# A change to a kernel

A Trainium2 kernel in raw Bass. Each change is traced through the code before it is run; then its result is given, and at the end why.

## The inputs

From the reference program:

~~~python
kernel_name = 'mk_adaln_d2_jaxref_r4_88abc0'
~~~

The reference program's inputs, by name, type and shape:

~~~text
L0_attn_hidden_states: float32 [16, 512, 256]
L0_attn_Wq: float32 [256, 256]
L0_attn_Wk: float32 [256, 256]
L0_attn_Wv: float32 [256, 256]
L0_attn_Wlr: float32 [32, 256]
L0_attn_Wg: float32 [256, 256]
L0_attn_Wo: float32 [256, 256]
L0_attn_cq: float32 [256, 4]
L0_attn_ck: float32 [256, 4]
L0_attn_cv: float32 [256, 4]
L0_attn_W_in_init: float32 [1, 4, 16, 16]
L0_attn_W_out_init: float32 [1, 4, 16, 16]
L0_attn_ln_g: float32 [16]
L0_attn_ln_b: float32 [16]
L0_ffn_U1: float32 [256, 64]
L0_ffn_V1: float32 [64, 1024]
L0_ffn_b1: float32 [1024]
L0_ffn_U2: float32 [1024, 64]
L0_ffn_V2: float32 [64, 256]
L0_ffn_b2: float32 [256]
L0_c: float32 [16, 256]
L0_wmod: float32 [256, 1536]
L1_attn_w_attn: float32 [768, 256]
L1_attn_w_proj: float32 [256, 256]
L1_ffn_W_r: float32 [256, 256]
L1_ffn_W_k: float32 [256, 256]
L1_ffn_W_v: float32 [256, 256]
L1_ffn_mu_r: float32 [256]
L1_ffn_mu_k: float32 [256]
L1_c: float32 [16, 256]
L1_wmod: float32 [256, 1536]
~~~

## The kernel

This version passes the check below. Parts that the changes do not touch are left out, as marked.

~~~python
from contextlib import ExitStack
import numpy as np
import concourse.bass as bass
from concourse import mybir
P = 128
BATCH, TOK, DIM = 16, 512, 256
HEADS, HD = 16, 16
KT = DIM // P
TT = TOK // P
INNER, CHUNK, TAPS = 4, 16, 4
D_FF, RANK = 1024, 64
FT = D_FF // P
WINDOW, NGLOB = 64, 4
GROUP_B = P // HEADS
GROUPS = BATCH // GROUP_B
BLOCK = 128
BLOCKS = TOK // BLOCK
CPB = BLOCK // CHUNK
QF = 32
FRAMES = TOK // QF
HF, QTR = FRAMES // 2, FRAMES // 4
KEYS = WINDOW + QF + NGLOB
QUADS = HEADS // 4
ROWS = INNER * CHUNK
PROD = ROWS * HD
BASE_LR = 0.001
EPS = 1e-5
MASKED = -3.0e38
N_MOD = 6
LAYERS = 2
ARENA = 36816
ALU = mybir.AluOpType
ACT = mybir.ActivationFunctionType
AX = mybir.AxisListType
# ... lines 35 to 37 left out
    def __init__(self, sem, names):
        self.sem, self.names, self.marked = sem, list(names), 0
        self.index = {name: k for k, name in enumerate(self.names)}
        assert len(self.index) == len(self.names)
    def mark(self, name):
        assert self.names[self.marked % len(self.names)] == name, (self.names[self.marked % len(self.names)], name)
        self.marked += 1
        return self.sem
    def at(self, n, name):
        return (n + 1) * len(self.names) + self.index[name] + 1
    def before(self, n, name):
        return n * len(self.names) + self.index[name] + 1
QKV = ["q0", "q1", "k0", "k1", "v0", "v1"]
def adaln_two_layers(nc, x, w_in, taps, w_out, ln_g, ln_b, w_in_init, w_out_init, u1, v1, b1, u2, v2, b2,
                     cond, wmod, w_attn, w_proj, w_r, w_k, w_v, mu, ident_c, blocks_c, parity_c, mask_c, out):
    ctx = ExitStack()
    with ctx:
        def sb(name, shape, dt=F32):
            return ctx.enter_context(nc.sbuf_tensor(name, shape, dt))
        def sem(name):
            return ctx.enter_context(nc.semaphore(name))
        psum = ctx.enter_context(nc.psum_tensor("psum", [P, 8, 512], F32))
        bank = [psum[:, i] for i in range(8)]
        def dram(name, shape):
            return nc.dram_tensor(name, shape, F32, kind="Internal").ap()
# ... lines 63 to 78 left out
        ident = sb("ident", [P, P])
        identb = sb("identb", [P, P], BF16)
        mean16 = sb("mean16", [P, P])
        parity = sb("parity", [P, 7])
        mask_sb = sb("mask_sb", [P, 4, KT * KEYS], BF16)
        state0 = sb("state0", [P, 2, ROWS])
        modc = sb("modc", [P, LAYERS * N_MOD * KT, BATCH])
# ... lines 86 to 88 left out
        def carve(*shape):
            size = int(np.prod(shape))
            ap = arena[:, top[0]:top[0] + size]
            top[0] += size
            assert top[0] <= ARENA, top[0]
            if len(shape) == 2:
                ap = ap.rearrange("p (a b) -> p a b", a=shape[0])
            if len(shape) == 3:
                ap = ap.rearrange("p (a b c) -> p a b c", a=shape[0], b=shape[1])
            return ap
# ... lines 99 to 101 left out
        g_raw = carve(2 * LAYERS * DIM)
        g_sign = carve(2 * LAYERS * DIM)
        g_size = carve(2 * LAYERS * DIM)
        top[0] = 0
        a_x = carve(TT, DIM)
        a_xhat = carve(TT, DIM)
        a_stat = carve(TT, 6)
        a_mv = carve(TT, 2)
        a_std = carve(TT)
        a_rstd = carve(TT)
        a_modb = carve(2 * KT)
        a_h = carve(KT, TOK)
        a_acc = carve(6, TOK)
        a_gate = carve(KT, TOK)
        a_lr = carve(TOK)
        top[0] = 0
        scan_keep = carve(PROD)
        k_blk, q_blk, v_blk = (carve(HD, BLOCK) for _ in range(3))
        lr_blk = carve(2, BLOCK)
        o_blk = carve(HD, BLOCK)
        sq_blk = carve(2, HD, BLOCK)
        norm, rnorm, nsq = carve(2, BLOCK), carve(2, BLOCK), carve(2, BLOCK)
        lr_abs, lr_exp, lr_ln, lr_fin = (carve(2, BLOCK) for _ in range(4))
        t_dve, t_kv, t_g, t_b2, t_q, t_o, run = (carve(PROD) for _ in range(7))
        t_q8, t_q4, t_q2, t_o2 = carve(PROD // 2), carve(PROD // 4), carve(PROD // 8), carve(PROD // 2)
        win, win1, wout2, wout, d_in, d_out = (carve(ROWS) for _ in range(6))
        s_a, e_k, e_p, p_out1, k_hat, s_b, e_b, p_in1, s_q, e_q, q_hat = (carve(ROWS) for _ in range(11))
        s_2, e_2, p_2 = (carve(2 * INNER, CHUNK) for _ in range(3))
        m_k, z_k, r_k, rl_k, m_q, z_q, r_q = (carve(CHUNK) for _ in range(7))
        m_p, z_p, r_p, rl_p, m_b, z_b, r_b, rl_b = (carve(INNER) for _ in range(8))
        m_2, z_2, r_2, rl_2 = (carve(2 * INNER) for _ in range(4))
        top[0] = 0
        SLOTS = range(2)
        c_x = [carve(TT, DIM) for _ in SLOTS]
        c_xy = [carve(TT * DIM) for _ in SLOTS]
        c_xhat = [t.rearrange("p (a b) -> p a b", a=TT) for t in c_xy]
        c_y = [t.rearrange("p (t k q) -> p t k q", t=TT, k=KT) for t in c_xy]
        c_stat = [carve(TT, 6) for _ in SLOTS]
        c_mv = [carve(TT, 2) for _ in SLOTS]
        c_std = [carve(TT) for _ in SLOTS]
        c_rstd = [carve(TT) for _ in SLOTS]
        c_modb = [carve(3, 2 * KT) for _ in SLOTS]
        c_pick = [carve(P) for _ in SLOTS]
        c_h = [carve(KT, TOK + 1) for _ in SLOTS]
        c_vt = c_xhat
        c_wo = [carve(KT, DIM) for _ in SLOTS]
        c_wp = [carve(KT, DIM) for _ in SLOTS]
        c_wv = [carve(KT, DIM) for _ in SLOTS]
        c_v2 = [carve(DIM) for _ in SLOTS]
        c_soft = [carve(2, 4, KEYS) for _ in SLOTS]
        c_max, c_sum, c_rec = ([carve(4) for _ in SLOTS] for _ in range(3))
        c_pt = [carve(4 * P) for _ in SLOTS]
        c_yeven = [carve(KT * QTR, QF) for _ in SLOTS]
        base = top[0]
        c_o, c_gate, c_osq, c_ostd = ([carve(KT, TOK) for _ in SLOTS] for _ in range(4))
        top[0] = base
        c_pq = [carve(2, TOK) for _ in SLOTS]
        c_p, c_qr = [t[:, 0] for t in c_pq], [t[:, 1] for t in c_pq]
        c_one = [t[RANK:RANK + 1] for t in c_pq]
        c_f = [carve(3, TOK) for _ in SLOTS]
        top[0] = base
        c_qb = [carve(KT, FRAMES, 4 * QF) for _ in SLOTS]
        c_k = [carve(KT, FRAMES, KEYS) for _ in SLOTS]
        c_v = [carve(FRAMES, DIM) for _ in SLOTS]
        top[0] = base
        c_d = [carve(KT, TOK) for _ in SLOTS]
        c_xr = [carve(KT, TOK) for _ in SLOTS]
        c_xk = [carve(KT, TOK) for _ in SLOTS]
        c_r = [carve(TT, DIM) for _ in SLOTS]
        c_kk = [carve(KT, TOK) for _ in SLOTS]
        c_rv = [carve(TT, DIM) for _ in SLOTS]
        held = sem("held")
        def hold(eng):
            eng.sem_inc(held, 1)
        cond_loaded, wmod_loaded = sem("cond_loaded"), sem("wmod_loaded")
        consts_loaded = sem("consts_loaded")
        weights_loaded = sem("weights_loaded")
        su_act = Steps(sem("su_act"), ["silu", "modc", "raw0", "raw1"])
        su_pe = Steps(sem("su_pe"), ["mod", "gate0", "gate1"])
        su_dve = Steps(sem("su_dve"), ["identb", "plus1", "plus2", "plus3", "plus4", "tap", "side", "sign", "size", "gates"])
        x_loaded = sem("x_loaded")
        a_stored = {t: sem(f"stored_{t}") for t in QKV + ["g0", "g1", "lr"]}
        ln_dve = Steps(sem("ln_dve"), [f"st{t}" for t in range(TT)] + [f"ag{t}" for t in range(TT)] + ["rec"]
                       + [f"xh{t}" for t in range(TT)])
        ln_act = Steps(sem("ln_act"), ["modb", "std", "h0", "h1"])
        ln_pe = Steps(sem("ln_pe"), ["t0", "t1"])
        pr_pe = Steps(sem("pr_pe"), QKV + ["g0", "g1", "lr"])
        pr_act = Steps(sem("pr_act"), ["tap0", "tap1", "tap2", "silu0", "tap3", "silu1", "tap4", "silu2", "tap5",
                                       "silu3", "g0", "silu4", "g1", "silu5", "lr"])
        pr_dve = Steps(sem("pr_dve"), [f"c{t}{j}" for t in range(6) for j in (1, 2, 3)])
        blk_loaded = sem("blk_loaded")
        o_stored = sem("o_stored")
        scan_ready = Steps(sem("scan_ready"), ["ones", "zeros"])
        st_dve = Steps(sem("st_dve"), ["in", "out"])
        bl_act = Steps(sem("bl_act"), ["sq_q", "sq_k", "abs", "sqrt", "exp", "ln"])
        bl_dve = Steps(sem("bl_dve"), ["n_q", "n_k", "rec", "k", "lr"])
        bl_pool = Steps(sem("bl_pool"), ["q"])
        re_act = Steps(sem("re_act"), ["ek", "ep", "eb", "eq", "e2"])
        re_pool = Steps(sem("re_pool"), ["sq_mul", "sq8", "sq4", "sq2", "sq1", "g1", "b2", "g2", "o_mul", "o2", "o1"])
        re_dve = Steps(sem("re_dve"), [
            "a0_mul", "a0", "kmax", "ksub", "pmax", "psub", "ksum", "krec", "klr", "kh", "kv", "psum", "prec", "plr",
            "p1", "carry", "run", "b1_mul", "b1", "bmax", "bsub", "qmax", "qsub", "d_out1", "wout2", "bsum", "brec",
            "blr", "pin", "d1_mul", "d1", "win1", "a1_mul", "a1", "b2", "max2", "sub2", "qsum", "qrec", "qh",
            "sum2", "rec2", "lr2", "p2", "d2_mul", "d2", "win", "d_out2", "wout"])
        c_ready = sem("c_ready")
        c_loaded = [sem(f"c_loaded{s}") for s in SLOTS]
        out_stored = [sem(f"out_stored{s}") for s in SLOTS]
        FRAMED = 3 * TT + 1
        v_framed = [sem(f"v_framed{s}") for s in SLOTS]
        ATT = [(f, s) for f in range(FRAMES) for s in SLOTS]
        TURNED, Y_BANKS = 2, (3, 6, 7)
        def y_bank(s, quarter):
            return bank[Y_BANKS[(len(SLOTS) * quarter + s) % len(Y_BANKS)]]
        def ends_quarter(f):
            return f % QTR == QTR - 1
        ln_names = lambda i, s: [f"st{i}{s}{t}" for t in range(TT)] + [f"ag{i}{s}{t}" for t in range(TT)]
        xh_names = lambda i, s: [f"rec{i}{s}"] + [f"xh{i}{s}{t}" for t in range(TT)]
        def each(*fs):
            return [n for s in SLOTS for f in fs for n in f(s)]
        def att_pe():
            names = []
            for t in range(len(ATT) + 3):
                names += [f"{what}{s}{f}" for what, lag in (("s", 0), ("t", 2), ("pv", 3)) if 0 <= t - lag < len(ATT)
                          for f, s in [ATT[t - lag]]]
            return names
        def att_act():
            names = []
            for t in range(len(ATT) + 5):
                names += [f"{what}{s}{f}" for what, lag in (("exp", 0), ("pt", 2)) if 0 <= t - lag < len(ATT) for f, s in [ATT[t - lag]]]
                if 0 <= t - 4 < len(ATT) and ends_quarter(ATT[t - 4][0]):
                    names.append(f"ye{ATT[t - 4][1]}{ATT[t - 4][0] // QTR}")
            return names
        def att_dve():
            names = []
            for t in range(len(ATT) + 6):
                for what, lag in (("max", 0), ("sub", 0), ("sum", 1), ("arec", 1)):
                    if 0 <= t - lag < len(ATT):
                        names.append(f"{what}{ATT[t - lag][1]}{ATT[t - lag][0]}")
                if 0 <= t - 5 < len(ATT) and ends_quarter(ATT[t - 5][0]):
                    names.append(f"y{ATT[t - 5][1]}{ATT[t - 5][0] // QTR}")
            return names
        c_dve = Steps(sem("c_dve"),
            each(lambda s: [f"pick{s}", f"modb{s}"])
            + each(lambda s: [f"wo{s}", f"v2{s}", f"wp{s}", f"wv{s}"])
            + each(lambda s: [f"oc{s}{k}" for k in range(KT)])
            + each(lambda s: [f"on{s}", f"og{s}", f"oz{s}"])
            + each(lambda s: [f"x1{s}0", f"x1{s}1"] + ln_names(1, s)) + each(lambda s: xh_names(1, s))
            + each(lambda s: [f"x2{s}0", f"x2{s}1"] + ln_names(2, s)) + each(lambda s: xh_names(2, s))
            + each(lambda s: [f"vt{s}1"]) + each(lambda s: [f"qb{s}1{j}" for j in range(4)])
            + each(lambda s: [f"ks{s}{g}" for g in range(4)]) + att_dve()
            + each(lambda s: [f"x3{s}0", f"x3{s}1"] + ln_names(3, s)) + each(lambda s: xh_names(3, s))
            + each(lambda s: [f"{m}{s}{k}" for k in range(KT) for m in ("xr", "xk")])
            + each(lambda s: [f"rv{s}0", f"rv{s}1"]))
        c_act = Steps(sem("c_act"),
            each(lambda s: [f"osq{s}{k}" for k in range(KT)]) + each(lambda s: [f"oln{s}{k}" for k in range(KT)])
            + each(lambda s: [f"orstd{s}"])
            + each(lambda s: [f"std1{s}"]) + each(lambda s: [f"h1{s}{k}" for k in range(KT)])
            + each(lambda s: [f"p{s}"]) + [f"gelu{s}{f}" for f in range(FT) for s in SLOTS] + each(lambda s: [f"qr{s}"])
            + each(lambda s: [f"std2{s}"]) + each(lambda s: [f"h2{s}{k}" for k in range(KT)])
            + each(lambda s: [f"vt{s}0"]) + each(lambda s: [f"qb{s}0{j}" for j in range(4)])
            + each(lambda s: [f"ks{s}{g}" for g in range(4)]) + att_act()
            + each(lambda s: [f"std3{s}"]) + each(lambda s: [f"h3{s}{k}" for k in range(KT)])
            + each(lambda s: [f"r{s}0", f"r{s}1", f"kk{s}0", f"kk{s}1"]))
        def ffn_pe():
            names = [f"v1{s}{f}" for s in SLOTS for f in range(3)]
            for f in range(FT):
                for s in SLOTS:
                    names.append(f"u2{s}{f}")
                    if f + 3 < FT:
                        names.append(f"v1{s}{f + 3}")
            return names
        c_pe = Steps(sem("c_pe"),
            each(lambda s: [f"gb{s}0", f"gb{s}1", f"mean{s}0", f"mean{s}1"])
            + each(lambda s: [f"var{s}0", f"var{s}1"]) + each(lambda s: [f"wo{s}0", f"wo{s}1"])
            + each(lambda s: [f"turn1{s}0", f"turn1{s}1"]) + each(lambda s: [f"u1{s}"]) + ffn_pe()
            + each(lambda s: [f"v2{s}0", f"v2{s}1"]) + each(lambda s: [f"turn2{s}0", f"turn2{s}1"])
            + each(lambda s: [f"vt{s}0", f"vt{s}1"]) + each(lambda s: [f"q{s}0", f"q{s}1"])
            + each(lambda s: [f"k{s}0", f"k{s}1"]) + att_pe()
            + each(lambda s: [f"wp{s}0", f"wp{s}1"]) + each(lambda s: [f"turn3{s}0", f"turn3{s}1"])
            + each(lambda s: [f"r{s}0", f"r{s}1", f"kk{s}0", f"kk{s}1"]) + each(lambda s: [f"vv{s}0", f"vv{s}1"]))
        c_pool = Steps(sem("c_pool"),
            each(lambda s: [f"one{s}"]) + each(lambda s: [f"pad{s}{j}" for j in range(4)])
            + [f"prob{s}{f}" for f, s in ATT]
            + each(lambda s: [f"d{s}"]) + each(lambda s: [f"kk{s}0", f"kk{s}1"]) + each(lambda s: [f"x4{s}0", f"x4{s}1"]))
        block = ctx.enter_context(nc.Block())
        def phase_a_done(eng):
            eng.wait_ge(pr_act.sem, pr_act.before(BATCH, "lr"))
            eng.wait_ge(pr_dve.sem, pr_dve.before(BATCH, "c53"))
            eng.wait_ge(pr_pe.sem, pr_pe.before(BATCH, "lr"))
            for s in a_stored.values():
                eng.wait_ge(s, 16 * BATCH)
        NBLK = GROUPS * BLOCKS
        @block.sync
        def _(sp):
            sp.dma_start(cond_sb, cond.rearrange("l (k p) b -> p l k b", p=P)).then_inc(cond_loaded, 16)
            for layer in range(LAYERS):
                sp.dma_start(wmod_sb[:, layer], wmod[layer].rearrange("(k p) n -> p k n", p=P)).then_inc(wmod_loaded, 16)
            for dst, src in ((ident[:], ident_c), (mean16[:], blocks_c), (parity[:], parity_c)):
                sp.dma_start(dst, src).then_inc(consts_loaded, 16)
            for dst, src in (
                (w_in_sb[:], w_in.rearrange("(k p) n -> p k n", p=P)),
                (taps_sb[:], taps.rearrange("(k p) n -> p k n", p=P)),
                (w_out_sb[:], w_out.rearrange("(k p) n -> p k n", p=P)),
                (lngb_sb[:, 0:1], ln_g),
                (lngb_sb[:, 1:2], ln_b),
                (u1_sb[:], u1.rearrange("(k p) n -> p k n", p=P)),
                (v1_sb[0:RANK], v1),
                (v1_sb[RANK:RANK + 1], b1),
                (u2_sb[:], u2.rearrange("(k p) n -> p k n", p=P)),
                (v2_sb[0:RANK], v2),
                (v2_sb[RANK:RANK + 1], b2),
                (w_attn_sb[:], w_attn.rearrange("(k p) n -> p k n", p=P)),
                (w_proj_sb[:], w_proj.rearrange("(k p) n -> p k n", p=P)),
                (w_rkv_sb[:, 0], w_r.rearrange("(k p) n -> p k n", p=P)),
                (w_rkv_sb[:, 1], w_k.rearrange("(k p) n -> p k n", p=P)),
                (w_rkv_sb[:, 2], w_v.rearrange("(k p) n -> p k n", p=P)),
                (mu_sb[:], mu),
                (mask_sb[:], mask_c),
            ):
                sp.dma_start(dst, src).then_inc(weights_loaded, 16)
            for g in range(GROUP_B):
# ... lines 323 to 328 left out
            def load_x(n):
                sp.dma_start(a_x, x[bass.ds(n, 1)].rearrange("o (t p) d -> p (o t) d", p=P)).then_inc(x_loaded, 16)
            def stores(n):
                for t, name in enumerate(QKV):
                    sp.wait_ge(pr_act.sem, pr_act.at(n, f"silu{t}"))
                    dst = qkv_d[t // KT][bass.ds(n, 1)].rearrange("o c t -> (o c) t")[(t % KT) * P:(t % KT + 1) * P]
                    sp.dma_start(dst, a_acc[:, t]).then_inc(a_stored[name], 16)
                for k in range(KT):
                    sp.wait_ge(pr_act.sem, pr_act.at(n, f"g{k}"))
                    dst = gate_d[bass.ds(n, 1)].rearrange("o c t -> (o c) t")[k * P:(k + 1) * P]
                    sp.dma_start(dst, a_gate[:, k]).then_inc(a_stored[f"g{k}"], 16)
                sp.wait_ge(pr_act.sem, pr_act.at(n, "lr"))
                sp.dma_start(lr_d[bass.ds(n, 1)].rearrange("o c t -> (o c) t"), a_lr[0:2 * HEADS]).then_inc(a_stored["lr"], 16)
# ... lines 342 to 361 left out
            with sp.Fori(0, BATCH // 2) as i:
# ... lines 363 to 370 left out
                for s in SLOTS:
# ... lines 372 to 375 left out
                    for back in range(3):
                        for j in range(TT):
# ... lines 378 to 380 left out
                            sp.dma_start(c_v[s][rows, first:FRAMES:TT], c_vt[s][j * QF:(j + 1) * QF, 0:len(frames)]).then_inc(v_framed[s], 16)
                    sp.dma_start(c_v[s][WINDOW + QF:KEYS], c_vt[s][0:NGLOB, 0:1].broadcast_to([NGLOB, FRAMES, DIM])).then_inc(v_framed[s], 16)
                for s in SLOTS:
                    b = i * 2 + s
# ... lines 385 to 392 left out
        def _(pe):
# ... lines 394 to 397 left out
            for layer in range(LAYERS):
                for m in range(N_MOD * KT):
                    col = (layer * N_MOD * KT + m) * BATCH
                    for k in range(KT):
                        mm = pe.matmul(bank[0][:, col:col + BATCH], wmod_sb[:, layer, k, m * P:(m + 1) * P],
                                       cond_silu[:, layer, k], start=(k == 0), stop=(k == KT - 1))
            mm.then_inc(su_pe.mark("mod"), 1)
            for layer in range(LAYERS):
                for j, which in enumerate((2, 5)):
                    for k in range(KT):
                        mm = pe.matmul(bank[1 + layer][0:BATCH, j * DIM:(j + 1) * DIM], cond_silu[:, layer, k],
                                       wmod_sb[:, layer, k, which * DIM:(which + 1) * DIM],
                                       start=(k == 0), stop=(k == KT - 1))
                mm.then_inc(su_pe.mark(f"gate{layer}"), 1)
            def turn(m):
                pe.wait_ge(ln_dve.sem, ln_dve.at(m, "xh3"))
                pe.wait_ge(ln_act.sem, ln_act.before(m, "h1"))
                for k in range(KT):
                    for t in range(TT):
                        mm = pe.transpose(bank[k][:, t * P:(t + 1) * P], a_xhat[:, t, k * P:(k + 1) * P], ident[:])
                    mm.then_inc(ln_pe.mark(f"t{k}"), 1)
            def project(n):
                pe.wait_ge(ln_act.sem, ln_act.at(n, "h1"))
                for j, name in enumerate(QKV + ["g0", "g1", "lr"]):
# ... lines 422 to 428 left out
                        pe.wait_ge(pr_act.sem, pr_act.before(n, "g0"))
                    elif name == "q1":
                        pe.wait_ge(pr_act.sem, pr_act.before(n, "g1"))
                    elif name == "k0":
                        pe.wait_ge(pr_act.sem, pr_act.before(n, "lr"))
                    else:
                        pe.wait_ge(pr_dve.sem, pr_dve.before(n, f"c{j}3"))
                    rows = 2 * HEADS if name == "lr" else P
                    for k in range(KT):
                        mm = pe.matmul(bank[2 + j % 6][0:rows], w_in_sb[:, k, j * P:j * P + rows], a_h[:, k],
                                       start=(k == 0), stop=(k == KT - 1))
                    mm.then_inc(pr_pe.mark(name), 1)
            pe.wait_ge(consts_loaded, 48)
            pe.wait_ge(weights_loaded, 16 * (18 + 2 * GROUP_B))
            pe.wait_ge(su_act.sem, su_act.at(0, "modc"))
            turn(0)
            pe.wait_ge(su_act.sem, su_act.at(0, "raw1"))
            with pe.Fori(0, BATCH - 1) as n:
                project(n)
                turn(n + 1)
            project(BATCH - 1)
            phase_a_done(pe)
            with pe.Fori(0, BATCH // 2) as i:
                B = lambda s, j: bank[4 * s + j]
                for s in SLOTS:
                    pe.wait_ge(c_dve.sem, c_dve.at(i, f"pick{s}"))
                    pe.wait_ge(c_dve.sem, c_dve.before(i, f"rv{s}1"))
                    for layer in range(LAYERS):
                        mm = pe.matmul(B(s, layer)[:], c_pick[s][0:BATCH], gates_row[:, layer * 2 * DIM:(layer + 1) * 2 * DIM],
                                       start=True, stop=True)
                        mm.then_inc(c_pe.mark(f"gb{s}{layer}"), 1)
                    pe.wait_ge(c_loaded[s], 48 * (i + 1))
                    pe.wait_ge(c_act.sem, c_act.before(i, f"kk{s}1"))
                    for k in range(KT):
                        mm = pe.matmul(B(s, 2 + k)[:], mean16[:], c_o[s][:, k], start=True, stop=True)
                        mm.then_inc(c_pe.mark(f"mean{s}{k}"), 1)
                for s in SLOTS:
                    for k in range(KT):
                        pe.wait_ge(c_act.sem, c_act.at(i, f"osq{s}{k}"))
                        pe.wait_ge(c_dve.sem, c_dve.at(i, f"oc{s}{k}"))
                        mm = pe.matmul(B(s, 2 + k)[:], mean16[:], c_osq[s][:, k], start=True, stop=True)
                        mm.then_inc(c_pe.mark(f"var{s}{k}"), 1)
                def rows_out(s, name, lhs, rhs, banks):
                    for a in range(2):
                        for j in range(2):
                            for k in range(KT):
                                mm = pe.matmul(B(s, banks[a])[:, j * DIM:(j + 1) * DIM], lhs(k, 2 * a + j), rhs(k),
                                               start=(k == 0), stop=(k == KT - 1))
                        mm.then_inc(c_pe.mark(f"{name}{s}{a}"), 1)
                def tok(t):
                    return slice(t * P, (t + 1) * P)
                def turn_c(s, stage, banks):
                    pe.wait_ge(c_dve.sem, c_dve.at(i, f"xh{stage}{s}3"))
                    for k in range(KT):
                        for t in range(TT):
                            mm = pe.transpose(B(s, banks[k])[:, tok(t)], c_xhat[s][:, t, k * P:(k + 1) * P], ident[:])
                        mm.then_inc(c_pe.mark(f"turn{stage}{s}{k}"), 1)
                for s in SLOTS:
                    pe.wait_ge(c_dve.sem, c_dve.at(i, f"oz{s}"))
                    rows_out(s, "wo", lambda k, t: c_o[s][:, k, tok(t)], lambda k: c_wo[s][:, k], (0, 1))
                for s in SLOTS:
                    pe.wait_ge(c_act.sem, c_act.at(i, f"orstd{s}"))
                    turn_c(s, 1, (2, 3))
                for s in SLOTS:
                    pe.wait_ge(c_act.sem, c_act.at(i, f"h1{s}1"))
                    for k in range(KT):
                        mm = pe.matmul(B(s, 0)[0:RANK], u1_sb[:, k], c_h[s][:, k, 1:TOK + 1], start=(k == 0), stop=(k == KT - 1))
                    mm.then_inc(c_pe.mark(f"u1{s}"), 1)
                def up(s, f):
                    if f == 0:
                        pe.wait_ge(c_act.sem, c_act.at(i, f"p{s}"))
                        pe.wait_ge(c_pool.sem, c_pool.at(i, f"one{s}"))
                    if f >= 3:
                        pe.wait_ge(c_act.sem, c_act.at(i, f"gelu{s}{f - 3}"))
                    mm = pe.matmul(B(s, 1 + f % 3)[:], v1_sb[:, f * P:(f + 1) * P], c_p[s][0:RANK + 1], start=True, stop=True)
                    mm.then_inc(c_pe.mark(f"v1{s}{f}"), 1)
                for s in SLOTS:
                    for f in range(3):
                        up(s, f)
                for f in range(FT):
                    for s in SLOTS:
                        pe.wait_ge(c_act.sem, c_act.at(i, f"gelu{s}{f}"))
                        mm = pe.matmul(B(s, 0)[0:RANK], u2_sb[:, f], c_f[s][:, f % 3], start=(f == 0), stop=(f == FT - 1))
                        mm.then_inc(c_pe.mark(f"u2{s}{f}"), 1)
                        if f + 3 < FT:
                            up(s, f + 3)
                for s in SLOTS:
                    pe.wait_ge(c_act.sem, c_act.at(i, f"qr{s}"))
                    for a in range(2):
                        for j in range(2):
                            mm = pe.matmul(B(s, 1 + a)[:, j * DIM:(j + 1) * DIM], c_qr[s][0:RANK + 1, tok(2 * a + j)],
                                           c_v2[s][0:RANK + 1], start=True, stop=True)
                        mm.then_inc(c_pe.mark(f"v2{s}{a}"), 1)
                for s in SLOTS:
                    turn_c(s, 2, (3, 0))
                for s in SLOTS:
                    pe.wait_ge(c_act.sem, c_act.at(i, f"h2{s}{KT - 1}"))
                    pe.wait_ge(c_dve.sem, c_dve.at(i, f"x2{s}1"))
                    rows_out(s, "vt", lambda k, t: c_h[s][:, k, 1 + t * P:1 + (t + 1) * P], lambda k: w_attn_sb[:, k, 2 * DIM:3 * DIM], (1, 2))
                for which, banks in (("q", (3, 0)), ("k", (1, 2))):
                    for s in SLOTS:
                        if which == "k":
                            pe.wait_ge(c_act.sem, c_act.at(i, f"vt{s}0"))
                            pe.wait_ge(c_dve.sem, c_dve.at(i, f"vt{s}1"))
                        for m in range(KT):
                            j = ("q", "k").index(which) * KT + m
                            for k in range(KT):
                                mm = pe.matmul(B(s, banks[m])[:], w_attn_sb[:, k, j * P:(j + 1) * P], c_h[s][:, k, 1:TOK + 1],
                                               start=(k == 0), stop=(k == KT - 1))
                            mm.then_inc(c_pe.mark(f"{which}{s}{m}"), 1)
                for t in range(len(ATT) + 3):
                    if t < len(ATT):
                        f, s = ATT[t]
                        if f == 0:
                            pe.wait_ge(c_act.sem, c_act.at(i, "ks13"))
                            pe.wait_ge(c_dve.sem, c_dve.at(i, "ks13"))
                            pe.wait_ge(c_pool.sem, c_pool.at(i, "pad13"))
                        else:
                            pe.wait_ge(c_dve.sem, c_dve.at(i, f"sub{s}{f - 1}"))
                        for top in range(2):
                            pe.matmul(B(s, top)[:, 0:KT * KEYS], identb[:], mask_sb[:, min(f, 3)], start=True, stop=False,
                                      skip_group_check=True)
                        for k in range(KT):
                            for top in range(2):
                                rows = slice(64 * top, 64 * top + 64)
                                mm = pe.matmul(B(s, top)[:, k * KEYS:(k + 1) * KEYS], c_qb[s][rows, k, f],
                                               c_k[s][rows, k, f], start=False, stop=True, skip_group_check=True)
                        mm.then_inc(c_pe.mark(f"s{s}{f}"), 1)
                    if 0 <= t - 2 < len(ATT):
                        f, s = ATT[t - 2]
                        pe.wait_ge(c_pool.sem, c_pool.at(i, f"prob{s}{f}"))
                        if t - 2 > 0:
                            g, r = ATT[t - 3]
                            pe.wait_ge(c_act.sem, c_act.at(i, f"pt{r}{g}"))
                        for u in range(QUADS):
                            mm = pe.transpose(bank[TURNED][0:KEYS, tok(u)], c_soft[s][:, f % 2, u], ident[:])
                        mm.then_inc(c_pe.mark(f"t{s}{f}"), 1)
                    if 0 <= t - 3 < len(ATT):
                        f, s = ATT[t - 3]
                        if f == 0:
                            pe.wait_ge(v_framed[s], 16 * FRAMED * (i + 1))
                        pe.wait_ge(c_act.sem, c_act.at(i, f"pt{s}{f}"))
                        turn = len(SLOTS) * (f // QTR) + s
                        if f % QTR == 0 and turn >= len(Y_BANKS):
                            before = turn - len(Y_BANKS)
                            pe.wait_ge(c_dve.sem, c_dve.at(i, f"y{before % 2}{before // 2}"))
                        for u in range(QUADS):
                            top, k = u // 2, u % 2
                            for pr in range(2):
                                head = (k * P + 64 * top) // HD + 2 * pr
                                row = 64 * top + 32 * pr
                                col = (k * QTR + f % QTR) * 2 * QF
                                mm = pe.matmul(y_bank(s, f // QTR)[row:row + 32, col:col + 2 * QF],
                                               c_v[s][0:KEYS, f, head * HD:(head + 2) * HD],
                                               c_pt[s][0:KEYS, u * P + 64 * pr:u * P + 64 * pr + 64],
                                               start=True, stop=True)
                        mm.then_inc(c_pe.mark(f"pv{s}{f}"), 1)
                for s in SLOTS:
                    pe.wait_ge(c_dve.sem, c_dve.at(i, f"y{s}3"))
                    rows_out(s, "wp", lambda k, t: c_y[s][:, t, k], lambda k: c_wp[s][:, k], (0, 1))
                for s in SLOTS:
                    turn_c(s, 3, (2, 3))
                for s in SLOTS:
                    pe.wait_ge(c_dve.sem, c_dve.at(i, f"xk{s}{KT - 1}"))
                    rows_out(s, "r", lambda k, t: c_xr[s][:, k, tok(t)], lambda k: w_rkv_sb[:, 0, k], (0, 1))
                    for m in range(KT):
                        for k in range(KT):
                            mm = pe.matmul(B(s, 2 + m)[:], w_rkv_sb[:, 1, k, m * P:(m + 1) * P], c_xk[s][:, k],
                                           start=(k == 0), stop=(k == KT - 1))
                        mm.then_inc(c_pe.mark(f"kk{s}{m}"), 1)
                for s in SLOTS:
                    pe.wait_ge(c_pool.sem, c_pool.at(i, f"kk{s}1"))
                    pe.wait_ge(c_act.sem, c_act.at(i, f"r{s}1"))
                    rows_out(s, "vv", lambda k, t: c_kk[s][:, k, tok(t)], lambda k: c_wv[s][:, k], (0, 1))
        @block.scalar
        def _(act):
            for st in (su_act, ln_act, pr_act, bl_act, re_act, c_act):
                act.sem_inc(st.sem, len(st.names))
            act.wait_ge(cond_loaded, 16)
            act.activation(cond_silu, cond_sb, ACT.Silu).then_inc(su_act.mark("silu"), 1)
            act.wait_ge(su_pe.sem, su_pe.at(0, "mod"))
            act.activation(modc[:].rearrange("p a b -> p (a b)"), bank[0][:, 0:LAYERS * N_MOD * KT * BATCH], ACT.Copy).then_inc(su_act.mark("modc"), 1)
            for layer in range(LAYERS):
                act.wait_ge(su_pe.sem, su_pe.at(0, f"gate{layer}"))
                act.activation(g_raw[0:BATCH, layer * 2 * DIM:(layer + 1) * 2 * DIM], bank[1 + layer][0:BATCH], ACT.Copy).then_inc(su_act.mark(f"raw{layer}"), 1)
            def norm_a(m):
                act.wait_ge(su_dve.sem, su_dve.at(0, "gates"))
                act.wait_ge(ln_act.sem, ln_act.before(m, "h1"))
                ins = act.activation(a_modb, modc[:, 0:2 * KT, bass.ds(m, 1)].rearrange("p a o -> p (a o)"), ACT.Copy)
                ins.then_inc(ln_act.mark("modb"), 1)
                act.wait_ge(ln_dve.sem, ln_dve.at(m, "ag3"))
                act.activation(a_std, a_mv[:, :, 1], ACT.Sqrt, bias=parity[:, 6:7]).then_inc(ln_act.mark("std"), 1)
            def modulate_a(m):
                act.wait_ge(ln_act.sem, ln_act.at(m, "modb"))
                act.wait_ge(pr_pe.sem, pr_pe.before(m, "lr"))
                for k in range(KT):
                    act.wait_ge(ln_pe.sem, ln_pe.at(m, f"t{k}"))
                    ins = act.activation(a_h[:, k], bank[k][:], ACT.Identity, bias=a_modb[:, k:k + 1], scale=a_modb[:, KT + k:KT + k + 1])
                    ins.then_inc(ln_act.mark(f"h{k}"), 1)
            def evacuate(n):
                def tap(t):
                    act.wait_ge(pr_pe.sem, pr_pe.at(n, QKV[t]))
                    act.wait_ge(a_stored[QKV[t]], 16 * n)
                    col = (t // KT) * TAPS + TAPS - 1
                    ins = act.activation(a_acc[:, t], bank[2 + t][:], ACT.Copy, scale=taps_sb[:, t % KT, col:col + 1])
                    ins.then_inc(pr_act.mark(f"tap{t}"), 1)
                def silu(t):
                    act.wait_ge(pr_dve.sem, pr_dve.at(n, f"c{t}3"))
                    act.activation(a_acc[:, t], a_acc[:, t], ACT.Silu).then_inc(pr_act.mark(f"silu{t}"), 1)
                def gate(k):
                    act.wait_ge(pr_pe.sem, pr_pe.at(n, f"g{k}"))
                    act.wait_ge(a_stored[f"g{k}"], 16 * n)
                    act.activation(a_gate[:, k], bank[2 + k][:], ACT.Copy).then_inc(pr_act.mark(f"g{k}"), 1)
                tap(0), tap(1), tap(2), silu(0), tap(3), silu(1), tap(4), silu(2), tap(5), silu(3)
                gate(0), silu(4), gate(1), silu(5)
                act.wait_ge(pr_pe.sem, pr_pe.at(n, "lr"))
                act.wait_ge(a_stored["lr"], 16 * n)
                ins = act.activation(a_lr[0:2 * HEADS], bank[4][0:2 * HEADS], ACT.Copy, bias=BASE_LR)
                ins.then_inc(pr_act.mark("lr"), 1)
            norm_a(0)
            modulate_a(0)
            with act.Fori(0, BATCH - 1) as n:
                norm_a(n + 1)
                evacuate(n)
                modulate_a(n + 1)
            evacuate(BATCH - 1)
            phase_a_done(act)
            with act.Fori(0, NBLK) as n:
                act.wait_ge(blk_loaded, 64 * (n + 1))
                act.wait_ge(bl_dve.sem, bl_dve.before(n, "n_k"))
                act.activation(sq_blk[:, 0], q_blk, ACT.Square).then_inc(bl_act.mark("sq_q"), 1)
                act.activation(sq_blk[:, 1], k_blk, ACT.Square).then_inc(bl_act.mark("sq_k"), 1)
                act.activation(lr_abs, lr_blk, ACT.Abs).then_inc(bl_act.mark("abs"), 1)
                act.wait_ge(bl_dve.sem, bl_dve.at(n, "n_k"))
                act.activation(norm, nsq, ACT.Sqrt).then_inc(bl_act.mark("sqrt"), 1)
                act.wait_ge(bl_act.sem, bl_act.at(n, "abs"))
                act.activation(lr_exp, lr_abs, ACT.Exp, scale=-1.0).then_inc(bl_act.mark("exp"), 1)
                act.wait_ge(bl_act.sem, bl_act.at(n, "exp"))
                act.activation(lr_ln, lr_exp, ACT.Ln, bias=1.0).then_inc(bl_act.mark("ln"), 1)
                with act.Fori(0, CPB) as j:
                    c = n * CPB + j
                    for name, step, buf, scale in (("ek", "ksub", e_k, 1.0), ("ep", "psub", e_p, 0.25), ("eb", "bsub", e_b, 0.25),
                                                   ("eq", "qsub", e_q, 1.0), ("e2", "sub2", e_2, 0.25)):
                        act.wait_ge(re_dve.sem, re_dve.at(c, step))
                        act.activation(buf, buf, ACT.Exp, scale=scale).then_inc(re_act.mark(name), 1)
            with act.Fori(0, BATCH // 2) as i:
                B = lambda s, j: bank[4 * s + j]
                def std(stage, s):
                    act.wait_ge(c_dve.sem, c_dve.at(i, f"ag{stage}{s}{TT - 1}"))
                    act.activation(c_std[s], c_mv[s][:, :, 1], ACT.Sqrt, bias=parity[:, 6:7]).then_inc(c_act.mark(f"std{stage}{s}"), 1)
# ... lines 679 to 689 left out
                def modulate(stage, s, banks):
                    for k in range(KT):
                        act.wait_ge(c_pe.sem, c_pe.at(i, f"turn{stage}{s}{k}"))
                        ins = act.activation(c_h[s][:, k, 1:TOK + 1], B(s, banks[k])[:], ACT.Identity,
                                             bias=c_modb[s][:, stage - 1, k:k + 1],
                                             scale=c_modb[s][:, stage - 1, KT + k:KT + k + 1])
                        ins.then_inc(c_act.mark(f"h{stage}{s}{k}"), 1)
# ... lines 697 to 717 left out
                def segments(dst, src):
                    blocks = src.rearrange("p (f q) -> p f q", q=QF)
                    return ((dst[:, 2:FRAMES, 0:QF], blocks[:, 0:FRAMES - 2]),
                            (dst[:, 1:FRAMES, QF:2 * QF], blocks[:, 0:FRAMES - 1]),
                            (dst[:, :, 2 * QF:3 * QF], blocks),
                            (dst[:, :, 3 * QF:KEYS], src[:, 0:NGLOB].unsqueeze(1).broadcast_to([P, FRAMES, NGLOB])))
                for s in SLOTS:
                    act.wait_ge(c_pe.sem, c_pe.at(i, f"vt{s}0"))
# ... lines 726 to 735 left out
                for t in range(len(ATT) + 5):
# ... lines 737 to 740 left out
                    if 0 <= t - 2 < len(ATT):
                        f, s = ATT[t - 2]
                        act.wait_ge(c_pe.sem, c_pe.at(i, f"t{s}{f}"))
                        if f > 0:
                            act.wait_ge(c_pe.sem, c_pe.at(i, f"pv{s}{f - 1}"))
                        act.activation(c_pt[s][0:KEYS], bank[TURNED][0:KEYS], ACT.Copy).then_inc(c_act.mark(f"pt{s}{f}"), 1)
                    if 0 <= t - 4 < len(ATT) and ends_quarter(ATT[t - 4][0]):
                        f, s = ATT[t - 4]
                        act.wait_ge(c_pe.sem, c_pe.at(i, f"pv{s}{f}"))
                        if f > QTR:
                            act.wait_ge(c_dve.sem, c_dve.at(i, f"y{s}{f // QTR - 1}"))
# ... lines 752 to 765 left out
        def _(pool):
# ... lines 767 to 822 left out
            with pool.Fori(0, BATCH // 2) as i:
# ... lines 824 to 832 left out
                for f, s in ATT:
                        pool.wait_ge(c_dve.sem, c_dve.at(i, f"arec{s}{f}"))
                        soft = c_soft[s][:, f % 2]
                        pool.tensor_tensor(soft, soft, c_rec[s].unsqueeze(2).broadcast_to([P, 4, KEYS]), ALU.mult).then_inc(c_pool.mark(f"prob{s}{f}"), 1)
                for s in SLOTS:
                    pool.wait_ge(c_act.sem, c_act.at(i, f"h3{s}{KT - 1}"))
# ... lines 839 to 850 left out
        def _(dve):
            for st in (su_dve, ln_dve, pr_dve, st_dve, bl_dve, re_dve, c_dve):
                dve.sem_inc(st.sem, len(st.names))
            dve.wait_ge(consts_loaded, 48)
            dve.tensor_copy(identb[:], ident[:]).then_inc(su_dve.mark("identb"), 1)
            dve.wait_ge(su_act.sem, su_act.at(0, "modc"))
            for j, layer_which in enumerate((1, 4, 7, 10)):
# ... lines 858 to 871 left out
            def normalise_a(m):
# ... lines 873 to 882 left out
                dve.wait_ge(ln_dve.sem, ln_dve.at(m, "rec"))
                dve.wait_ge(ln_pe.sem, ln_pe.before(m, "t1"))
                for t in range(TT):
                    dve.tensor_scalar(a_xhat[:, t], a_x[:, t], a_mv[:, t, 0:1], a_rstd[:, t:t + 1],
                                                  ALU.subtract, ALU.mult).then_inc(ln_dve.mark(f"xh{t}"), 1)
            def convolve(n):
                for t in range(6):
                    for j in (1, 2, 3):
                        if j == 1:
                            dve.wait_ge(pr_act.sem, pr_act.at(n, f"tap{t}"))
                        else:
                            dve.wait_ge(pr_dve.sem, pr_dve.at(n, f"c{t}{j - 1}"))
                        col = (t // KT) * TAPS + TAPS - 1 - j
                        ins = dve.scalar_tensor_tensor(out=a_acc[:, t, j:TOK], in0=bank[2 + t][:, 0:TOK - j],
                                                       scalar=taps_sb[:, t % KT, col:col + 1], in1=a_acc[:, t, j:TOK],
                                                       op0=ALU.mult, op1=ALU.add)
                        ins.then_inc(pr_dve.mark(f"c{t}{j}"), 1)
# ... lines 900 to 967 left out
                        dve.tensor_reduce(z_p, grid(e_p), AX.X, ALU.add).then_inc(re_dve.mark("psum"), 1)
                        dve.wait_ge(re_dve.sem, re_dve.at(c, "psum"))
# ... lines 970 to 1056 left out
            with dve.Fori(0, BATCH // 2) as i:
                B = lambda s, j: bank[4 * s + j]
# ... lines 1059 to 1071 left out
                def normalise(stage, s):
                    dve.wait_ge(c_act.sem, c_act.at(i, f"std{stage}{s}"))
                    dve.reciprocal(c_rstd[s], c_std[s]).then_inc(c_dve.mark(f"rec{stage}{s}"), 1)
                    dve.wait_ge(c_dve.sem, c_dve.at(i, f"rec{stage}{s}"))
                    for t in range(TT):
                        dve.tensor_scalar(c_xhat[s][:, t], c_x[s][:, t], c_mv[s][:, t, 0:1], c_rstd[s][:, t:t + 1],
                                               ALU.subtract, ALU.mult).then_inc(c_dve.mark(f"xh{stage}{s}{t}"), 1)
# ... lines 1079 to 1113 left out
                def segments(dst, src):
                    blocks = src.rearrange("p (f q) -> p f q", q=QF)
                    return ((dst[:, 2:FRAMES, 0:QF], blocks[:, 0:FRAMES - 2]),
                            (dst[:, 1:FRAMES, QF:2 * QF], blocks[:, 0:FRAMES - 1]),
                            (dst[:, :, 2 * QF:3 * QF], blocks),
                            (dst[:, :, 3 * QF:KEYS], src[:, 0:NGLOB].unsqueeze(1).broadcast_to([P, FRAMES, NGLOB])))
                for s in SLOTS:
                    dve.wait_ge(c_pe.sem, c_pe.at(i, f"vt{s}1"))
# ... lines 1122 to 1132 left out
                for t in range(len(ATT) + 6):
                    if t < len(ATT):
                        f, s = ATT[t]
                        dve.wait_ge(c_pe.sem, c_pe.at(i, f"s{s}{f}"))
                        sc = psum[:, 4 * s:4 * s + 2, 0:KT * KEYS].rearrange("p t (k y) -> p t k y", k=KT)
                        dve.tensor_reduce(quads(c_max[s]), sc, AX.X, ALU.max).then_inc(c_dve.mark(f"max{s}{f}"), 1)
                        dve.wait_ge(c_dve.sem, c_dve.at(i, f"max{s}{f}"))
                        if f >= 2:
                            dve.wait_ge(c_pe.sem, c_pe.at(i, f"t{s}{f - 2}"))
                        dve.tensor_tensor(c_soft[s][:, f % 2].rearrange("p (t k) y -> p t k y", t=2), sc,
                                          quads(c_max[s]).unsqueeze(3).broadcast_to([P, 2, KT, KEYS]), ALU.subtract).then_inc(c_dve.mark(f"sub{s}{f}"), 1)
                    if 0 <= t - 1 < len(ATT):
                        f, s = ATT[t - 1]
# ... lines 1146 to 1175 left out
def kernel(**inputs):
    import concourse.bacc as bacc
    from concourse.bass_utils import run_bass_kernel_spmd
    def a(name):
        return np.asarray(inputs[name])
    def turned(name):
        return np.ascontiguousarray(a(name).T)
    def row(name):
        return np.ascontiguousarray(a(name).reshape(1, -1))
# ... lines 1185 to 1192 left out
    parity[:, 6] = EPS
    q, key = part[:, None] % QF, np.arange(KEYS)[None, :]
    local = (key <= q + WINDOW) & (key > q) & (key < WINDOW + QF)
    glob = key >= WINDOW + QF
    seen = [local & (key >= WINDOW), (local & (key >= QF)) | ((key >= QF) & (key < QF + NGLOB)),
            local | (key < NGLOB), local | glob]
    mask = np.stack([np.tile(np.where(m, 0.0, MASKED), (1, KT)) for m in seen], axis=1).astype(mybir.dt.np(BF16))
    arrays = {
# ... lines 1201 to 1204 left out
        "ln_g": np.tile(a("L0_attn_ln_g"), P // HD).reshape(P, 1),
        "ln_b": np.tile(a("L0_attn_ln_b"), P // HD).reshape(P, 1),
# ... lines 1207 to 1219 left out
    args = [nc.dram_tensor(n, v.shape, mybir.dt.from_np(v.dtype), kind="ExternalInput").ap() for n, v in arrays.items()]
    args.append(nc.dram_tensor("out", (BATCH, TOK, DIM), F32, kind="ExternalOutput").ap())
# ... lines 1222 to 1225 left out
~~~

## The check

Each version is built for the chip and then run in the instruction-level simulator with its race detector on. The run must end, and the outputs must be finite and agree with the reference within bounds. A version can fail by a data race, a semaphore race, a deadlock, NaN or inf, wrong values, a read of memory that it has not written, or a refusal by the build. The simulator fills memory that was never written with NaN and refuses most reads of bytes that still belong to an earlier tile.

## Change 1, to the kernel above

~~~diff
--- before.py
+++ after.py
@@ -209,6 +209,7 @@
         FRAMED = 3 * TT + 1
         v_framed = [sem(f"v_framed{s}") for s in SLOTS]
         ATT = [(f, s) for f in range(FRAMES) for s in SLOTS]
+        WARM = {"s0": 9, "t0": 10, "t1": 4, "pv0": 4, "t2": 2, "pv1": 2}
         TURNED, Y_BANKS = 2, (3, 6, 7)
         def y_bank(s, quarter):
             return bank[Y_BANKS[(len(SLOTS) * quarter + s) % len(Y_BANKS)]]
@@ -536,6 +537,11 @@
                                 mm = pe.matmul(B(s, banks[m])[:], w_attn_sb[:, k, j * P:(j + 1) * P], c_h[s][:, k, 1:TOK + 1],
                                                start=(k == 0), stop=(k == KT - 1))
                             mm.then_inc(c_pe.mark(f"{which}{s}{m}"), 1)
+                def stay_warm(step):
+                    for _ in range(WARM.get(step, 0)):
+                        pe.matmul(bank[Y_BANKS[2]][:, 0:2 * KT * KEYS], identb[:], mask_sb[:, 0:2].rearrange("p a b -> p (a b)"), start=True, stop=True)
+                pe.wait_ge(c_act.sem, c_act.at(i, "qb103"))
+                stay_warm("s0")
                 for t in range(len(ATT) + 3):
                     if t < len(ATT):
                         f, s = ATT[t]
@@ -554,6 +560,7 @@
                                 mm = pe.matmul(B(s, top)[:, k * KEYS:(k + 1) * KEYS], c_qb[s][rows, k, f],
                                                c_k[s][rows, k, f], start=False, stop=True, skip_group_check=True)
                         mm.then_inc(c_pe.mark(f"s{s}{f}"), 1)
+                    stay_warm(f"t{t - 2}")
                     if 0 <= t - 2 < len(ATT):
                         f, s = ATT[t - 2]
                         pe.wait_ge(c_pool.sem, c_pool.at(i, f"prob{s}{f}"))
@@ -563,6 +570,7 @@
                         for u in range(QUADS):
                             mm = pe.transpose(bank[TURNED][0:KEYS, tok(u)], c_soft[s][:, f % 2, u], ident[:])
                         mm.then_inc(c_pe.mark(f"t{s}{f}"), 1)
+                    stay_warm(f"pv{t - 3}")
                     if 0 <= t - 3 < len(ATT):
                         f, s = ATT[t - 3]
                         if f == 0:
~~~

### Trace

1. Inventory.
 - Hunk 1 adds the Python dict `WARM`, keyed by step name.
 - Hunk 2 adds `stay_warm`, a matmul of `identb` by `mask_sb[:, 0:2]` into `bank[Y_BANKS[2]]`, which is bank 7. It also adds a PE wait on `c_act` at `qb103` and a call for `s0` (9 matmuls).
 - Hunk 3 calls it for `t{t - 2}` before the transposes.
 - Hunk 4 calls it for `pv{t - 3}` before the value matmuls.
 - None of the added matmuls increments a semaphore.

2. When do the calls fire? `s0` fires once per pair, before the loop. `t0` fires at t=2 (10), `t1` at t=3 (4), `pv0` at t=3 (4), `t2` at t=4 (2) and `pv1` at t=4 (2). At t=0 the strings are `t-2` and `pv-3`, which miss the dict. At t=17 and at t=34 nothing matches. Bank 7 is therefore touched only up to t=4.

3. Operand shapes. KEYS = 64+32+4 = 100 and KT*KEYS = 200. The output is [128, 400] fp32, 1600 bytes, inside one 2 KiB bank. `mask_sb` is [P, 4, 200], so slots 0:2 are adjacent and merge to [P, 400], at most 512 moving columns. Both operands are BF16, the stationary one is 128x128, and the output is fp32 PSUM. The operands are legal.

4. Are the operands written first? `mask_sb` is the last of 18 loads in the list, and PE has waited `16 * (18 + 2 * GROUP_B)`. `identb` is DVE's first instruction. The old first use of it followed `ks13`; the new one precedes that wait. Before the k projection PE waits for `c_dve.at(i, "vt11")`, a much later DVE instruction. The Trainium skill's PSUM page calls the VectorE queue strict FIFO, and `identb` also precedes every DVE tick through `ln_dve` and `c_dve`. Neither buffer lies in the arena, and no printed line rewrites either. Defined data, then.

5. Who still reads bank 7 at the `s0` burst? Bank 7 is `B(1, 3)`. Its writers this iteration are mean/var for slot 1, turn1, `v1` with f%3 = 2, turn2 with k=0 (banks (3,0)), and finally q with m=0 for slot 1. The k projection uses banks 5 and 6, and `vt` and `v2` also use 5 and 6. The last tenant is thus q m=0. Its reader carries the name `qb10j` in `c_act`, while DVE carries `qb11j` for m=1 in bank 4. The bodies are left out; the `vt{s}0` on ACT, `vt{s}1` on DVE split follows the same pattern. The new wait is at j=3, the last of ACT's four for slot 1, so all four reads are done. Earlier ACT readers (`oln`, `h1`, gelu, `h2`) precede it in the same queue, and DVE readers of the mean are behind `x21` and `vt11`.

6. Can the new wait hang? `qb103` exists in `c_act`: `each` gives qb000..qb003, then qb100..qb103. ACT reaches it after `vt00` and `vt10` and needs the q matmuls, which PE issued before the wait. PE has also issued the k matmuls already. No ACT step between needs a score. The wait is `>=` on a counter that only ACT raises, and `at(i, ...)` has the same form as its neighbours. It ends.

7. Does anyone touch bank 7 during t=2..4? DVE scores read banks 0,1 or 4,5. ACT `pt` reads bank 2. `y_bank` gives (s0,q0) bank 3 and (s1,q0) bank 6; evacuation of quarter 0 starts with ATT index 6 or later. No ACT or DVE access to bank 7 is found.

8. First real use of bank 7: f=4, s=0, ATT index 8, at t=11, with turn = 2, below 3, so no wait. The preceding warm writes are PE's own, and matmuls start and complete in program order. Is there a different row tile? Warm uses K=128 and the value matmuls K=100 from partition 0, so both use the full row span. The 64-row score matmuls write banks 0,1,4,5 only.

9. Could warm values survive into an output? The `pv` matmuls all use `start=True`. Rows 0,32,64,96 and columns (k*4 + f%4)*64 for k=0,1 and four frames cover 128 x 512. Every element is overwritten before `y`/`ye`. Cleared bits in bank 7 affect no open group: scores accumulate in other banks and the warm calls fall between closed groups.

10. Finiteness: MASKED is -3.0e38, in BF16 range; times 1 plus zeros stays finite. `Steps.mark` order is untouched, since the new matmuls mark nothing.

11. Weighing. The riskiest access is the nine-matmul burst into bank 7 just after the q projection. `pe.wait_ge(c_act.sem, c_act.at(i, "qb103"))` closes it, provided the left-out evacuation follows its names. Everything else is ordered on PE itself. A pass is forecast; the residual risk is a bank race with an unseen reader.

Verdict before the run: it passes the check (chance of passing: 91 in 100).

### Result

The version passed the check.

## Why change 1 passed

A near version failed with a data race:

~~~text
PsumBankConflict: PSUM bank conflict (core 0): PE WRITE(psum) and the earlier Activation READ(psum) both use PSUM bank 7, partitions 0-31, and nothing orders them: the earlier instruction is Activation instruction #728 and engine PE is only synchronized with Activation instructions through #720.
Prior Instruction I-2442 : ACT Activation out=[dt.float32@arena_set+17444:[[36816, 128], [128, 16], [1, 32]]] in=[dt.float32@psum_set+3584:[[4096, 128], [1, 512]], 0, dt.float32@parity_set+3:[[7, 128], [1, 1]], 0] func=ActivationFunctionType.Copy  update:S[c_act]++1
[cut]
~~~

From that version to this one:

~~~diff
--- before.py
+++ after.py
@@ -210,5 +210,5 @@
         v_framed = [sem(f"v_framed{s}") for s in SLOTS]
         ATT = [(f, s) for f in range(FRAMES) for s in SLOTS]
-        WARM = (9, 2, 3, 2)
+        WARM = {"s0": 9, "t0": 10, "t1": 4, "pv0": 4, "t2": 2, "pv1": 2}
         TURNED, Y_BANKS = 2, (3, 6, 7)
         def y_bank(s, quarter):
@@ -538,11 +538,10 @@
                                                start=(k == 0), stop=(k == KT - 1))
                             mm.then_inc(c_pe.mark(f"{which}{s}{m}"), 1)
-                def stay_warm(n):
-                    for _ in range(n):
+                def stay_warm(step):
+                    for _ in range(WARM.get(step, 0)):
                         pe.matmul(bank[Y_BANKS[2]][:, 0:2 * KT * KEYS], identb[:], mask_sb[:, 0:2].rearrange("p a b -> p (a b)"), start=True, stop=True)
-                stay_warm(WARM[0])
+                pe.wait_ge(c_act.sem, c_act.at(i, "qb103"))
+                stay_warm("s0")
                 for t in range(len(ATT) + 3):
-                    if 1 <= t <= 3:
-                        stay_warm(WARM[t])
                     if t < len(ATT):
                         f, s = ATT[t]
@@ -562,4 +561,5 @@
                                                c_k[s][rows, k, f], start=False, stop=True, skip_group_check=True)
                         mm.then_inc(c_pe.mark(f"s{s}{f}"), 1)
+                    stay_warm(f"t{t - 2}")
                     if 0 <= t - 2 < len(ATT):
                         f, s = ATT[t - 2]
@@ -571,4 +571,5 @@
                             mm = pe.transpose(bank[TURNED][0:KEYS, tok(u)], c_soft[s][:, f % 2, u], ident[:])
                         mm.then_inc(c_pe.mark(f"t{s}{f}"), 1)
+                    stay_warm(f"pv{t - 3}")
                     if 0 <= t - 3 < len(ATT):
                         f, s = ATT[t - 3]
~~~

The weak point is the first warm burst into bank 7, which is `B(1, 3)`. Its last tenant is slot 1's q projection with m=0, since q uses banks `(3, 0)`. Before the k projection PE waits on ACT only up to `vt{s}0`, which in the `c_act` list precedes every `qb`.

`pe.wait_ge(c_act.sem, c_act.at(i, "qb103"))` covers the last of ACT's four `qb10j` steps before `stay_warm("s0")`.

The near version ran `stay_warm(WARM[0])` with no such wait. Its message names an ACT read at `psum_set+3584`, which is 7 × 512, hence bank 7. PE was synchronized through #720 and the reader is #728. Eight names follow `vt10` up to `qb103`, so the reader is likely `qb103` itself.

The deciding rule comes from the message and from the Trainium skill's PSUM page: two engines on one bank and quadrant must be ordered. Without the bursts, the `ks13` wait before the first score covered these reads, because `ks13` follows `qb103` on ACT.

Later bursts stay clear: they end at t=4, and the first value matmul into bank 7 comes at t=11 on PE itself, with `start=True`; the value matmuls of four frames together cover all 512 columns.

On a chip. No chip run of this version is shown, and a pass in the simulator leaves that open.

The trace in hindsight. The forecast was right. Step 5 decided it: it named q m=0 as bank 7's last tenant and `qb103` as the last read. That step rested on left-out evacuation lines; the near version's message now confirms an ACT Copy from bank 7, and the pass settles the doubt about an unseen reader in the checked run. One slip in step 5: "behind `x21` and `vt11`". No `c_dve` step has the name `x21`; PE's wait `f"x2{s}1"` gives `x211` for slot 1. The conclusion stands. The remaining counts hold on recount: 400 columns, 1600 bytes, 18 listed loads, bursts at t=2 to 4, ATT index 8 at t=11, turn 2.

To carry over. When filler matmuls are added to keep TensorE busy, find the last tenant of the PSUM bank they write and check that TensorE waits for that tenant's last reader before the first filler. A wait that protected the bank's next real use may come too late.
